# A change to a kernel

A Trainium2 kernel in raw Bass for eight cores. Each change is traced through the code before it is run; then its result is given, and at the end why.

## The inputs

From the reference program:

~~~python
kernel_name = 'mk_xattn_seq_d2_seqx_r8_2a8e5c'
~~~

The reference program's inputs, by name, type and shape, before any split over the cores:

~~~text
x: float32 [128, 64, 128]
ctx_768: float32 [128, 64, 96]
mask_BxS2_if1: int32 [128, 64]
L0_xattn_wq1: float32 [1024, 128]
L0_xattn_wk1: float32 [1024, 128]
L0_xattn_wv1: float32 [1024, 128]
L0_xattn_wo1: float32 [128, 1024]
L0_xattn_bo1: float32 [128]
L0_xattn_wq2: float32 [1024, 128]
L0_xattn_wk2: float32 [1024, 96]
L0_xattn_wv2: float32 [1024, 96]
L0_xattn_wo2: float32 [128, 1024]
L0_xattn_bo2: float32 [128]
L0_xattn_w_geglu: float32 [1024, 128]
L0_xattn_b_geglu: float32 [1024]
L0_xattn_w_ffout: float32 [128, 512]
L0_xattn_b_ffout: float32 [128]
L0_xattn_ln1_g: float32 [128]
L0_xattn_ln1_b: float32 [128]
L0_xattn_ln2_g: float32 [128]
L0_xattn_ln2_b: float32 [128]
L0_xattn_ln3_g: float32 [128]
L0_xattn_ln3_b: float32 [128]
L1_xattn_Wq: float32 [128, 1024]
L1_xattn_Wk: float32 [96, 1024]
L1_xattn_Wv: float32 [96, 1024]
L1_xattn_Wo: float32 [1024, 128]
L1_xattn_gamma: float32 [128]
L1_xattn_beta: float32 [128]
~~~

## The kernel

This version passes the check below. Parts that the changes do not touch are left out, as marked.

~~~python
from contextlib import ExitStack
import numpy as np
import concourse.bass as bass
from concourse import mybir
from concourse.alu_op_type import AluOpType as ALU
F32 = mybir.dt.float32
F32R = mybir.dt.float32r
I32 = mybir.dt.int32
ACT = mybir.ActivationFunctionType
AX_X = mybir.AxisListType.X
NCORES = 8
P = 128
ALL_NB, SEQ, D = 128, 64, 128
NB = ALL_NB // NCORES
CD = 96
BPG = 4
TOK = BPG * SEQ
TPG = TOK // P
NG = NB // BPG
ROWS = NB * SEQ
TILES = ROWS // P
FF = 4 * D
FC = FF // P
EPS = 1e-5
MASKED = -1e30
WARM_UP = 10
MASK_STEPS = 7
HALF = 512
class Attn:
    def __init__(self, name, first, heads, kw, ctx, scale):
        self.name, self.first, self.heads, self.kw, self.ctx, self.scale = name, first, heads, kw, ctx, scale
        self.narrow = heads == 16
        self.fills = ([0, 1], [2, 3], [4, 5], [6, 7]) if self.narrow else ([], [0, 1], [2], [3])
        self.wide = heads * SEQ
SELF = Attn("self", 0, 16, D, False, 64 ** -0.5)
CROSS = Attn("cross", NG, 16, CD, True, 64 ** -0.5)
LAST = Attn("last", 2 * NG, 8, CD, True, 128 ** -0.5)
STEPS = range(-2, LAST.first + NG + 2)
NARROW_UNITS = 2 * LAST.first
UNITS = 2 * (LAST.first + NG)
def attn(v):
    for a in (SELF, CROSS, LAST):
        if a.first <= v < a.first + NG:
            return a
    return None
def group(v):
    return v - attn(v).first
def unit_attn(u):
    return attn(u // 2) if 0 <= u < UNITS else None
def narrow(u):
    return 0 <= u < NARROW_UNITS
def scored(v, s):
    if s % 2 or not attn(v):
        return []
    if not attn(v + 1):
        return [2 * v, 2 * v + 1] if s == 0 else []
    return [2 * v + s // 2]
def scores_total(u):
    return 4 * min(u + 1, NARROW_UNITS) + 2 * max(u + 1 - NARROW_UNITS, 0)
def pv_total(u):
    return 4 * (u + 1)
FFN_NORM, END_NORM = 2 * NG, 3 * NG
def norm_slots(m):
    if m < FFN_NORM:
        return (m - 2, 0), (m - 2, 1)
    ready = m - FFN_NORM + CROSS.first + 1 if m < END_NORM else m - END_NORM + LAST.first + 1
    return (ready, 3), (ready + 1, 0)
NORMS = range(END_NORM + NG)
STATS_AT = {norm_slots(m)[0]: m for m in NORMS}
ROWS_AT = {norm_slots(m)[1]: m for m in NORMS}
ONES_AT = {(LAST.first - 1, 2): 0, (LAST.first, 2): 1}
BIAS_AT = {(0, 0): 0, (0, 1): 1} | {(m - 2, 2): m for m in range(2, END_NORM)}
def norm_group(m):
    return m % NG
FOLDS = {(4, 0): [("fold_qk", 0), ("fold_qk", 1)], (5, 0): [("fold_last", 0), ("fold_last", 1)]}
def ffn_group(v):
    f = v - CROSS.first - 2
    return f if 0 <= f < NG else None
def fills(v, s):
    return [("query", v + 1, k) for k in attn(v + 1).fills[s]] if attn(v + 1) else []
def turns(u):
    return [("turn", u, h) for h in range(2 if narrow(u) else 1)] if unit_attn(u) else []
def first_half(v, s):
    f = ffn_group(v)
    uses = fills(v, s) + turns(2 * v + s // 2 - 1) + FOLDS.get((v, s), [])
    if s == 2 and f is not None:
        uses += [("gate", f, 0), ("gate", f, 1)]
    if s == 0 and attn(v + 1) is LAST:
        uses.append(("head", v + 1))
    return uses
def second_half(v, s):
    u, f, q = 2 * v + s // 2, ffn_group(v), fills(v, s)
    val = [("value", u, h) for h in range(2)] if unit_attn(u) else []
    uses = q[0:1] + val[0:1]
    if s == 1 and f is not None:
        uses.append(("ffn_head", f))
    uses += q[1:2] + val[1:2]
    if s == 3 and f is not None:
        uses += [("up", f, 0), ("up", f, 1)]
    if s == 3 and attn(v + 2) in (SELF, CROSS):
        uses.append(("head", v + 2))
    if narrow(u - 2):
        uses.append(("proj", u - 2))
    if s == 3 and f is not None:
        uses.append(("down", f))
    return uses
SPLIT_USES = ("head", "ffn_head", "fold_qk", "fold_last")
BANKS = 4
RING = {}
HIGHS = {}
for _v in STEPS:
    for _s in range(4):
        for _u in second_half(_v, _s) if _s % 2 else first_half(_v, _s):
            RING[_u] = len(RING)
            if _u[0] in SPLIT_USES:
                HIGHS[_u] = len(HIGHS)
SELF_SPLITS = [("q", 0), ("k", 0), ("q", 1), ("k", 1), ("v", 0), ("v", 1)]
SPLITS = {(0, 0): ("ctx", 0), (0, 1): ("ctx", 1), (0, 2): ("q", 0), (0, 3): ("k", 0), (1, 0): ("q", 1), (1, 1): ("k", 1),
          (1, 3): ("v", 0), (2, 1): ("v", 1), (3, 1): ("wg", 0), (3, 2): ("wg", 1)}
SPLIT_AT = {job: n for n, job in enumerate(SPLITS.values())}
PART = {"q": 0, "k": 8, "v": 16}
def on_act(use):
    if use[0] == "query":
        return use[2] % 2 == 0 or (attn(use[1]).narrow and use[1] > 0)
    if use[0] == "turn":
        return not narrow(use[1])
    return use[0] == "value"
def matmul3(pe, out, w, v):
    (w_hi, w_lo), (v_hi, v_lo) = w, v
    pe.matmul(out, w_lo, v_hi, start=True, stop=False)
    pe.matmul(out, w_hi, v_lo, start=False, stop=False)
    return pe.matmul(out, w_hi, v_hi, start=False, stop=True)
def wait(eng, sem, value):
    if value > 0:
        eng.wait_ge(sem, value)
VECS = ("L0_xattn_ln2_g", "L0_xattn_ln2_b", "L0_xattn_ln3_g", "L0_xattn_ln3_b", "L1_xattn_gamma", "L1_xattn_beta",
        "L0_xattn_bo1", "L0_xattn_bo2", "L0_xattn_b_ffout")
def build(nc, t, out):
    with ExitStack() as stack:
        def sb(name, shape, dt=F32):
            return stack.enter_context(nc.sbuf_tensor(name, shape, dt))
        def sem(name):
            return stack.enter_context(nc.semaphore(name))
        def hi_lo(name, shape):
            return [sb(f"{name}_{n}", shape, F32R) for n in ("hi", "lo")]
        ps_s = stack.enter_context(nc.psum_tensor("ps_s", [P, 2 * HALF], F32))
        ps_o = stack.enter_context(nc.psum_tensor("ps_o", [P, 2 * HALF], F32))
        ps_ring = [stack.enter_context(nc.psum_tensor(f"ps_ring{i}", [P, HALF], F32)) for i in range(BANKS)]
        x = sb("x_rows", [P, TILES, D])
        ident = sb("ident", [P, P])
        qk = sb("qk", [P, 2, 8, 2 * TOK])
        yt = qk[:].rearrange("p n k t -> p n (k t)")[:, :, 0:BPG * HALF].rearrange("p n (b c) -> p n b c", b=BPG)
        vt = sb("vt", [P, 2, 2 * HALF])
# ... lines 154 to 164 left out
        moments = sb("moments", [P, TPG, 2])
        rstd = sb("rstd", [P, TPG])
# ... lines 167 to 175 left out
        mask_i = sb("mask_i", [P, ROWS], I32)[CD:CD + 1, :]
        hidden = sb("hidden", [P, FC, TOK])
        gate_t = sb("gate_t", [P, FC, TOK])
        orow = sb("orow", [P, 2, TPG, D])
        w_split = {a.name: hi_lo(f"w_{a.name}", [P, 24, P]) for a in (SELF, CROSS)}
        wo_t = {a.name: sb(f"wo_{a.name}", [P, 8, D]) for a in (SELF, CROSS)}
        fold_qk = hi_lo("fold_qk", [P, LAST.heads, CD])
        wg_t = [w[:, 0:8, :] for w in w_split["self"]]
        fold_vo = [w[:, 8:16, :] for w in w_split["self"]]
        wf_t = sb("wf_t", [P, FC, P])
        ln1 = sb("ln1", [P, 2, D])
        vecs = sb("vecs", [P, len(VECS), D])
        cols = sb("cols", [P, 2 * FC])
        raw_a, raw_b = sb("raw_a", [P, 24 * P]), sb("raw_b", [P, 24 * P])
        def views(buf, *parts):
            found, at = [], 0
            for rows, k, n in parts:
                found.append(buf[0:rows, at:at + k * n].rearrange("p (k n) -> p k n", k=k))
                at += k * n
            return found
        raw_self = raw_a[:, :].rearrange("p (k n) -> p k n", k=24)
        raw_cross = raw_b[:, :].rearrange("p (k n) -> p k n", k=24)
        wq_last, wk_last, wv_last = views(raw_a, (P, 8, P), (P, 8, CD), (P, 8, CD))
        wo_last, wg_raw = views(raw_b, (P, 8, P), (P, 8, P))
        def gain_bias(m):
            if m < NG:
                return ln1[:, 0, :], ln1[:, 1, :]
            at = {1: 0, 2: 2, 3: 4}[m // NG]
            return vecs[:, at, :], vecs[:, at + 1, :]
        def out_bias(m):
            return vecs[:, 6 + m // NG, :]
        x_first, x_second, x_rest = sem("x_first"), sem("x_second"), sem("x_rest")
        ln1_loaded, vecs_loaded, mask_loaded, ctx_loaded = sem("ln1_loaded"), sem("vecs_loaded"), sem("mask_loaded"), sem("ctx_loaded")
        self_loaded = [sem(f"self_loaded{i}") for i in range(3)]
        wo_loaded, cross_loaded = sem("wo_loaded"), sem("cross_loaded")
        last_loaded, ffn_loaded = sem("last_loaded"), sem("ffn_loaded")
        out_sent = [sem("out_sent0"), sem("out_sent1")]
        ident_ready, const_ready, mask_step = sem("ident_ready"), sem("const_ready"), sem("mask_step")
        ones_ready = sem("ones_ready")
        self_high, self_low = sem("self_high"), sem("self_low")
        split_high, split_low = sem("split_high"), sem("split_low")
        ring_done, ring_high = sem("ring_done"), sem("ring_high")
        ring_free = [sem(f"ring_free{i}") for i in range(BANKS)]
        scores_done, max_done, shifted, exp_done = sem("scores_done"), sem("max_done"), sem("shifted"), sem("exp_done")
        sum_done, recip_done, prob_ready = sem("sum_done"), sem("recip_done"), sem("prob_ready")
        pv_done, ot_copied = sem("pv_done"), sem("ot_copied")
        half_added, resid_done = sem("half_added"), sem("resid_done")
        stat, var_ready, scaled_ready, rstd_ready = sem("stat"), sem("var_ready"), sem("scaled_ready"), sem("rstd_ready")
        centred, rows_ready, biased = sem("centred"), sem("rows_ready"), sem("biased")
        def ring_bank(use):
            return ps_ring[RING[use] % BANKS]
        def ring_release(use):
            return ring_free[RING[use] % BANKS]
        def ring_filled(eng, use):
            eng.wait_ge(ring_done, RING[use] + 1)
        def ring_empty(eng, use):
            wait(eng, ring_release(use), RING[use] // BANKS)
        def ring_read(eng, uses):
            for bank in range(BANKS):
                found = [RING[u] // BANKS for u in uses if RING[u] % BANKS == bank]
                if found:
                    eng.wait_ge(ring_free[bank], max(found) + 1)
        def tokens(v, batch, n):
            return slice(group(v) * TOK + batch * SEQ, group(v) * TOK + (batch + n) * SEQ)
        def rows_of(g):
            return x[:, g * TPG:(g + 1) * TPG, :]
        def flat(rows):
            return rows.rearrange("p t d -> p (t d)")
        def split_job(job):
            name, c = job
            if name == "ctx":
                part = slice(512 * c, 512 * c + 512)
                return kt[0:CD, part], ct[0][0:CD, part], ct[1][0:CD, part]
            if name == "wg":
                return (w[:, 4 * c:4 * c + 4, :] for w in (wg_raw, *wg_t))
            at, rows = PART[name] + 4 * c, P if name == "q" else CD
            return (w[0:rows, at:at + 4, :] for w in (raw_cross, *w_split["cross"]))
        def self_split(n):
            name, c = SELF_SPLITS[n]
            at = PART[name] + 4 * c
            return (w[:, at:at + 4, :] for w in (raw_self, *w_split["self"]))
        def fold_parts(use):
            kind, c = use
            bank = ring_bank(use)
            if kind == "fold_qk":
                ps = bank[:, 0:4 * CD].rearrange("p (k r) -> p k r", k=4)
                mm = [(ps[:, k, :], wq_last[:, 4 * c + k, :], wk_last[:, 4 * c + k, :]) for k in range(4)]
                return ps, mm, [w[:, 4 * c:4 * c + 4, :] for w in fold_qk]
            ps = bank[0:CD, :].rearrange("p (k r) -> p k r", k=4)
            mm = [(ps[:, k, :], wv_last[:, 4 * c + k, :], wo_last[:, 4 * c + k, :]) for k in range(4)]
            return ps, mm, [w[0:CD, 4 * c:4 * c + 4, :] for w in fold_vo]
        def head_parts(use):
            ps = ring_bank(use)[:, 0:TOK]
            if use[0] == "ffn_head":
                return ps, [f[:, :] for f in fxt]
            return ps, [f[:, use[1] % 2, :] for f in xt]
        LAST_FOLDS = [(n, c) for n in ("fold_qk", "fold_last") for c in range(2)]
        block = stack.enter_context(nc.Block())
        @block.sync
        def _(sp):
            xr = t["x"].rearrange("b s d -> (b s) d").rearrange("(t p) d -> p t d", p=P)
            orows = out.rearrange("b s d -> (b s) d").rearrange("(t p) d -> p t d", p=P)
            def chunks(name, c=0, n=8):
                return t[name].rearrange("p (k n) -> p k n", k=8)[:, c:c + n, :]
            sp.dma_start(rows_of(0), xr[:, 0:TPG, :]).then_inc(x_first, 16)
            sp.dma_start(flat(ln1[:]), t["ln1"].to_broadcast([P, 2 * D])).then_inc(ln1_loaded, 16)
            for c in range(2):
                for name, at in (("wq1", 0), ("wk1", 8)):
                    sp.dma_start(raw_self[:, at + 4 * c:at + 4 * c + 4, :], chunks(name, 4 * c, 4)).then_inc(self_loaded[c], 16)
            sp.dma_start(rows_of(1), xr[:, TPG:2 * TPG, :]).then_inc(x_second, 16)
            sp.dma_start(raw_self[:, 16:24, :], chunks("wv1")).then_inc(self_loaded[2], 16)
            sp.dma_start(x[:, 2 * TPG:TILES, :], xr[:, 2 * TPG:TILES, :]).then_inc(x_rest, 16)
            sp.dma_start(kt[0:CD, :], t["ctx"]).then_inc(ctx_loaded, 16)
            sp.dma_start(flat(vecs[:]), t["vecs"].to_broadcast([P, len(VECS) * D])).then_inc(vecs_loaded, 16)
            sp.dma_start(wo_t["self"][:, :, :], chunks("wo1")).then_inc(wo_loaded, 16)
            for name, at, rows in (("wq2", 0, P), ("wk2", 8, CD), ("wv2", 16, CD)):
                sp.dma_start(raw_cross[0:rows, at:at + 8, :], chunks(name)).then_inc(cross_loaded, 16)
            sp.dma_start(wo_t["cross"][:, :, :], chunks("wo2")).then_inc(wo_loaded, 16)
            for e in range(2):
                sp.dma_start(mask_h[64 * e:64 * e + 64, :, :],
                             t["mask"].rearrange("(t e) s -> e t s", e=2)[e:e + 1].to_broadcast([64, TILES, SEQ]))\
                    .then_inc(mask_loaded, 16)
            sp.dma_start(mask_i, t["mask"].rearrange("(a b) s -> a (b s)", a=1)).then_inc(mask_loaded, 16)
            sp.dma_start(cols[:, :], t["b_geglu"]).then_inc(ffn_loaded, 16)
            sp.dma_start(wf_t[:, :, :], t["w_ffout"].rearrange("p (k n) -> p k n", k=FC)).then_inc(ffn_loaded, 16)
            sp.wait_ge(self_low, len(SELF_SPLITS))
            for dst, name in ((wq_last, "wq3"), (wk_last, "wk3"), (wv_last, "wv3")):
                sp.dma_start(dst, chunks(name)).then_inc(last_loaded, 16)
            sp.wait_ge(split_low, SPLIT_AT[("v", 1)] + 1)
            for dst, name in ((wg_raw, "w_geglu"), (wo_last, "wo3")):
                sp.dma_start(dst, chunks(name)).then_inc(last_loaded, 16)
            for g in range(NG):
                sp.wait_ge(rows_ready, END_NORM + g + 1)
                sp.dma_start(orows[:, g * TPG:(g + 1) * TPG, :], orow[:, g % 2, :, :]).then_inc(out_sent[g % 2], 16)
            for p in range(2):
                sp.wait_ge(out_sent[p], 16 * (NG // 2))
        @block.tensor
        def _(pe):
            pe.wait_ge(ident_ready, 2)
            for _ in range(WARM_UP):
                pe.matmul(ps_o[:, 0:P], ident[:, :], ident[:, :], start=True, stop=True)
            def head(use):
                ring_empty(pe, use)
                if use[0] == "ffn_head":
                    m = FFN_NORM + use[1]
                elif attn(use[1]) is LAST:
                    ring_read(pe, [("down", group(use[1]))])
                    m = None
                else:
                    m = use[1]
                if m is not None:
                    pe.wait_ge(rows_ready, m + 1)
                for k in range(TPG):
                    src = xrow[:, m % 2, k, :] if m is not None else x[:, group(use[1]) * TPG + k, :]
                    last = pe.transpose(ring_bank(use)[:, k * P:(k + 1) * P], src, ident[:, :])
                last.then_inc(ring_done, 1)
            def fold(use):
                pe.wait_ge(last_loaded, 16 * 5)
                ring_empty(pe, use)
                for o, w, v in fold_parts(use)[1]:
                    last = pe.matmul(o, w, v, start=True, stop=True)
                last.then_inc(ring_done, 1)
            def gate_or_up(use):
                kind, f, i = use
                if kind == "gate":
                    ring_read(pe, [("ffn_head", f)])
                    if f == 0:
                        pe.wait_ge(split_low, SPLIT_AT[("wg", 1)] + 1)
                ring_empty(pe, use)
                for j in range(2):
                    c = 2 * i + j + (FC if kind == "gate" else 0)
                    last = matmul3(pe, ring_bank(use)[:, j * TOK:(j + 1) * TOK], [w[:, c, :] for w in wg_t],
                                   [f_[:, :] for f_ in fxt])
                last.then_inc(ring_done, 1)
            def down(use):
                f = use[1]
                if f == 0:
                    pe.wait_ge(ffn_loaded, 32)
                ring_read(pe, [("up", f, 0), ("up", f, 1)])
                ring_empty(pe, use)
                for k in range(TPG):
                    for c in range(FC):
                        last = pe.matmul(ring_bank(use)[:, k * D:(k + 1) * D], hidden[:, c, k * P:(k + 1) * P],
                                         wf_t[:, c, :], start=(c == 0), stop=(c == FC - 1))
                last.then_inc(ring_done, 1)
            def queries(use):
                _, v, k = use
                a = attn(v)
                ring_empty(pe, use)
                if k == 0:
                    ring_read(pe, [("head", v)])
                if v == SELF.first and k in (0, 4):
                    pe.wait_ge(self_low, 2 if k == 0 else 4)
                if v == CROSS.first and k == 0:
                    pe.wait_ge(split_low, SPLIT_AT[("k", 1)] + 1)
                if v == LAST.first and k == 0:
                    ring_read(pe, LAST_FOLDS)
                rows = [f[:, v % 2, :] for f in xt]
                keys = [f[0:CD, tokens(v, 0, BPG)] for f in ct] if a.ctx else rows
                for j in range(2):
                    if a.narrow:
# ... lines 377 to 382 left out
            def scores(u):
# ... lines 384 to 387 left out
                if narrow(u):
                    wait(pe, shifted, u)
                    for m in range(4):
                        for e in range(2):
                            for c in range(2):
                                for r in range(2):
# ... lines 394 to 397 left out
                                    if (m, e) == (3, 1):
                                        mm.then_inc(scores_done, 1)
                    return
                wait(pe, shifted, max(u - 1, NARROW_UNITS))
# ... lines 402 to 404 left out
                for m in range(4):
                    for e in range(2):
                        for c in range(2):
# ... lines 408 to 410 left out
                            if (m, e) == (3, 1):
                                mm.then_inc(scores_done, 1)
            def turn(use):
                _, u, h = use
                pe.wait_ge(prob_ready, u + 1)
                ring_empty(pe, use)
                for m in range(4):
                    at = h * HALF + m * P
                    last = pe.transpose(ring_bank(use)[:, m * P:(m + 1) * P], prob[:, u % 2, at:at + P], ident[:, :])
                last.then_inc(ring_done, 1)
            def values(use):
                _, u, h = use
                v, p = divmod(u, 2)
                a = attn(v)
                if u == 2 * SELF.first and h == 0:
                    pe.wait_ge(self_low, len(SELF_SPLITS))
                if u == 2 * CROSS.first and h == 0:
                    pe.wait_ge(split_low, SPLIT_AT[("v", 1)] + 1)
                ring_empty(pe, use)
                if a.ctx:
                    keys = [f[0:CD, tokens(v, 2 * p, 2)] for f in ct]
                else:
                    keys = [f[:, v % 2, p * P:(p + 1) * P] for f in xt]
                w = [w[0:a.kw, PART["v"] + 4 * h:PART["v"] + 4 * h + 4, :] for w in w_split[a.name]] if a.narrow else \
                    [w[0:a.kw, 4 * h:4 * h + 4, :] for w in fold_vo]
                matmul3(pe, ring_bank(use)[:, :], keys, [x_.rearrange("e k d -> e (k d)") for x_ in w]).then_inc(ring_done, 1)
# ... lines 437 to 464 left out
            def project(use):
                u = use[1]
                a = unit_attn(u)
                if u in (2 * SELF.first, 2 * CROSS.first):
                    pe.wait_ge(wo_loaded, 16 if a is SELF else 32)
                pe.wait_ge(ot_copied, u + 1)
                ring_empty(pe, use)
                for j in range(8):
                    last = pe.matmul(ring_bank(use)[:, 0:D], ot[:, j, :], wo_t[a.name][:, j, :], start=(j == 0), stop=(j == 7))
                last.then_inc(ring_done, 1)
            for v in STEPS:
                f = ffn_group(v)
                for s in range(4):
# ... lines 478 to 512 left out
                    if unit_attn(u - 1):
                        heads_out(u - 1)
        def queries_out(eng, copy, use):
            _, v, k = use
            a, par = attn(v), v % 2
            ring_filled(eng, use)
            if a.narrow:
                copy(qk[:, par, k, :], ring_bank(use)[:, :]).then_inc(ring_release(use), 1)
            else:
                copy(yt[0:a.kw, par, :, 2 * k * SEQ:(2 * k + 2) * SEQ].rearrange("p b (h i) -> p b h i", h=2),
                     ring_bank(use)[0:a.kw, :].rearrange("p (h b i) -> p b h i", h=2, b=BPG)).then_inc(ring_release(use), 1)
        def turn_out(eng, copy, use):
            _, u, h = use
            ring_filled(eng, use)
            if u >= 2:
                eng.wait_ge(pv_done, pv_total(u - 2))
            copy(pt[:, u % 2, h * HALF:(h + 1) * HALF], ring_bank(use)[:, :]).then_inc(ring_release(use), 1)
        def values_out(eng, copy, use):
            _, u, h = use
            ring_filled(eng, use)
            if u >= 2:
                eng.wait_ge(pv_done, pv_total(u - 2))
            copy(vt[:, u % 2, h * HALF:(h + 1) * HALF], ring_bank(use)[:, :]).then_inc(ring_release(use), 1)
        @block.scalar
        def _(act):
            def copy(dst, src):
                return act.activation(dst, src, ACT.Copy)
            def high(use):
                ps, (hi, _) = head_parts(use) if "head" in use[0] else fold_parts(use)[::2]
                ring_filled(act, use)
                copy(hi, ps).then_inc(ring_high, 1)
            def gates(use):
                _, f, i = use
                ring_filled(act, use)
                if i == 0 and f == 0:
                    act.wait_ge(ffn_loaded, 32)
                if i == 0 and f > 0:
                    ring_read(act, [("up", f - 1, 0), ("up", f - 1, 1)])
                for j in range(2):
                    c = 2 * i + j
                    ins = act.activation(gate_t[:, c, :], ring_bank(use)[:, j * TOK:(j + 1) * TOK], ACT.Gelu,
                                         bias=cols[:, FC + c:FC + c + 1])
                ins.then_inc(ring_release(use), 1)
            def split_self(n):
                act.wait_ge(self_loaded[n // 2], 32 if n < 4 else 16)
                raw, hi, _ = self_split(n)
                copy(hi, raw).then_inc(self_high, 1)
            def exps(u):
                a = unit_attn(u)
                act.wait_ge(shifted, u + 1)
                p = prob[:, u % 2, 0:a.wide]
                act.activation(p, p, ACT.Exp, scale=a.scale).then_inc(exp_done, 1)
            def heads_copied(u):
                act.wait_ge(pv_done, pv_total(u))
                if u > 0:
                    ring_filled(act, ("proj", u - 1))
                copy(ot[:, :, :].rearrange("p j (e q) -> p e j q", e=2),
                     ps_o[:, :].rearrange("p (e j q) -> p e j q", e=2, j=8)).then_inc(ot_copied, 1)
            split_self(0)
            split_self(1)
            for v in STEPS:
                f = ffn_group(v)
                for s in range(4):
# ... lines 576 to 604 left out
                    if (v, s) == (-1, 1):
                        split_self(4)
                        split_self(5)
                    if (v, s) in SPLITS:
                        job = SPLITS[(v, s)]
                        loaded, total = {"ctx": (ctx_loaded, 1), "wg": (last_loaded, 5)}.get(job[0], (cross_loaded, 3))
                        act.wait_ge(loaded, 16 * total)
                        if job == ("wg", 0):
                            ring_filled(act, ("query", CROSS.first - 1, 7))
                        raw, hi, _ = split_job(job)
                        copy(hi, raw).then_inc(split_high, 1)
        @block.vector
        def _(dve):
            def copy(dst, src):
                return dve.tensor_copy(dst, src)
            def low(use):
                ps, (hi, lo) = head_parts(use) if "head" in use[0] else fold_parts(use)[::2]
                dve.wait_ge(ring_high, HIGHS[use] + 1)
                dve.tensor_tensor(lo, ps, hi, ALU.subtract).then_inc(ring_release(use), 1)
            def norm_stats(m):
                rows = rows_of(norm_group(m)) if m < END_NORM else orow[:, m % 2, :, :]
                if m == 0:
                    dve.wait_ge(x_first, 16)
                elif m == 1:
                    dve.wait_ge(x_second, 16)
                elif m == 2:
                    dve.wait_ge(x_rest, 16)
                elif m >= END_NORM:
                    dve.wait_ge(resid_done, m - END_NORM + 1)
                elif m >= NG:
                    ring_read(dve, [("proj", 2 * (m - NG)), ("proj", 2 * (m - NG) + 1)])
                for k in range(TPG):
                    dve.bn_stats(stats[:, k, :], rows[:, k, :]).then_inc(stat, 1)
                dve.wait_ge(stat, (TPG + 1) * m + TPG)
                dve.memset(carrier[:], 0.0).then_inc(stat, 1)
                for k in range(TPG):
                    ins = dve.bn_aggr(moments[:, k, :], stats[:, k, :])
                ins.then_inc(var_ready, 1)
            def norm_rows(m):
                src = rows_of(norm_group(m)) if m < END_NORM else orow[:, m % 2, :, :]
                dst = xrow[:, m % 2, :, :] if m < END_NORM else src
                if 2 <= m < END_NORM:
                    ring_filled(dve, ("head", m - 2) if m - 2 < FFN_NORM else ("ffn_head", m - 2 - FFN_NORM))
                gain, bias = gain_bias(m)
                if m == 0:
                    dve.wait_ge(ln1_loaded, 16)
                elif m == NG:
                    dve.wait_ge(vecs_loaded, 16)
                dve.wait_ge(var_ready, m + 1)
                for k in range(TPG):
                    ins = dve.scalar_tensor_tensor(out=dst[:, k, :], in0=src[:, k, :], scalar=moments[:, k, 0:1], in1=gain,
                                                   op0=ALU.subtract, op1=ALU.mult)
                ins.then_inc(centred, 1)
                dve.wait_ge(centred, m + 1)
                dve.wait_ge(rstd_ready, m + 1)
                for k in range(TPG):
                    ins = dve.scalar_tensor_tensor(out=dst[:, k, :], in0=dst[:, k, :], scalar=rstd[:, k:k + 1], in1=bias,
                                                   op0=ALU.mult, op1=ALU.add)
                ins.then_inc(rows_ready, 1)
            def residual(use):
                u = use[1]
                ring_filled(dve, use)
                dve.wait_ge(biased, u // 2 + 1)
                xs = x[:, 2 * group(u // 2) + u % 2, :]
                dve.tensor_tensor(xs, ring_bank(use)[:, 0:D], xs, ALU.add).then_inc(ring_release(use), 1)
            def last_residual(v):
                g = group(v)
                dve.wait_ge(pv_done, pv_total(2 * v + 1))
                ring_read(dve, [("down", g)])
                wait(dve, out_sent[g % 2], 16 * (g // 2))
                for c in range(2):
                    for e in range(2):
# ... lines 677 to 680 left out
                        if c == 0:
                            ins.then_inc(half_added, 1)
                    if c == 0:
                        dve.wait_ge(half_added, 2 * g + 2)
                ins.then_inc(resid_done, 1)
            def products(use):
                _, f, i = use
                ring_read(dve, [("gate", f, i)])
                ring_filled(dve, use)
                if i == 0 and f > 0:
                    ring_filled(dve, ("down", f - 1))
                for j in range(2):
                    c = 2 * i + j
                    ins = dve.scalar_tensor_tensor(out=hidden[:, c, :], in0=ring_bank(use)[:, j * TOK:(j + 1) * TOK],
                                                   scalar=cols[:, c:c + 1], in1=gate_t[:, c, :], op0=ALU.add, op1=ALU.mult)
                ins.then_inc(ring_release(use), 1)
            def add_down(use):
                f = use[1]
                ring_filled(dve, use)
                dve.wait_ge(biased, FFN_NORM + f + 1)
                xs = flat(rows_of(f))
                dve.tensor_tensor(xs, ring_bank(use)[:, 0:TOK], xs, ALU.add).then_inc(ring_release(use), 1)
            def split_self(n):
                raw, hi, lo = self_split(n)
                dve.wait_ge(self_high, n + 1)
                dve.tensor_tensor(lo, raw, hi, ALU.subtract).then_inc(self_low, 1)
            def mask_rows():
                dve.wait_ge(mask_loaded, 48)
                dve.wait_ge(ctx_loaded, 16)
                dve.tensor_scalar(kt[CD:CD + 1, :], mask_i, 0.0, MASKED, ALU.is_equal, ALU.mult).then_inc(mask_step, 1)
                dve.tensor_scalar(has_key[:], mask_h, 0.0, None, ALU.not_equal).then_inc(mask_step, 1)
                dve.wait_ge(mask_step, 2)
                dve.tensor_reduce(any_key[:], has_key[:], AX_X, ALU.max).then_inc(mask_step, 1)
                dve.wait_ge(mask_step, 3)
                dve.tensor_scalar(last_eps[:], any_key[:], 0.0, -3e38, ALU.is_equal, ALU.mult).then_inc(mask_step, 1)
                dve.wait_ge(mask_step, 4)
                dve.tensor_scalar(row_eps[:], last_eps[:], 10.0, None, ALU.mult).then_inc(mask_step, 1)
                dve.wait_ge(mask_step, 5)
                dve.tensor_tensor(last_eps[:], row_eps[:], row_eps[:], ALU.subtract).then_inc(mask_step, 1)
                dve.wait_ge(mask_step, 6)
                dve.tensor_scalar(row_eps[:], last_eps[:], EPS, None, ALU.add).then_inc(mask_step, 1)
            def heads_of(u, buf):
                a = unit_attn(u)
                return buf[:, u % 2, 0:a.wide].rearrange("p (q j) -> p q j", j=SEQ), smax[:, u % 2, 0:a.heads], ssum[:, u % 2, 0:a.heads]
            def shift(u):
                a = unit_attn(u)
                p, top, _ = heads_of(u, prob)
                ps = ps_s[:, :] if a.narrow else ps_s[:, u % 2 * HALF:(u % 2 + 1) * HALF]
                ps = ps.rearrange("p (q j) -> p q j", j=SEQ)
                dve.wait_ge(scores_done, scores_total(u))
                dve.tensor_reduce(top, ps, AX_X, ALU.max).then_inc(max_done, 1)
                dve.wait_ge(max_done, u + 1)
                if u >= 2:
                    ring_filled(dve, turns(u - 2)[-1])
                dve.tensor_tensor(p, ps, top.unsqueeze(2).to_broadcast([P, a.heads, SEQ]), ALU.subtract).then_inc(shifted, 1)
            def sums(u):
                p, _, total = heads_of(u, prob)
                dve.wait_ge(exp_done, u + 1)
                dve.tensor_reduce(total, p, AX_X, ALU.add).then_inc(sum_done, 1)
                dve.wait_ge(sum_done, u + 1)
                dve.reciprocal(total, total).then_inc(recip_done, 1)
# ... lines 742 to 789 left out
        def _(pool):
# ... lines 791 to 795 left out
            def root(m):
                pool.wait_ge(var_ready, m + 1)
                if m == END_NORM:
                    pool.wait_ge(mask_step, MASK_STEPS)
                g = norm_group(m)
                e = eps[:] if m < END_NORM else row_eps[:, g * TPG:(g + 1) * TPG]
                pool.tensor_tensor(varp[:], moments[:, :, 1], e, ALU.add).then_inc(scaled_ready, 1)
                pool.wait_ge(scaled_ready, m + 1)
                pool.tensor_tensor(rstd[:], varp[:], mhalf[:], ALU.pow).then_inc(rstd_ready, 1)
            def add_bias(m):
                if m == 0:
                    pool.wait_ge(vecs_loaded, 16)
                pool.wait_ge(rows_ready, m + 1)
                xs = rows_of(norm_group(m))
                pool.tensor_tensor(xs, xs, out_bias(m).unsqueeze(1).to_broadcast([P, TPG, D]), ALU.add).then_inc(biased, 1)
            def weigh(u):
                a = unit_attn(u)
                pool.wait_ge(recip_done, u + 1)
                p = prob[:, u % 2, 0:a.wide].rearrange("p (q j) -> p q j", j=SEQ)
                pool.tensor_tensor(p, p, ssum[:, u % 2, 0:a.heads].unsqueeze(2).to_broadcast([P, a.heads, SEQ]),
                                   ALU.mult).then_inc(prob_ready, 1)
            for v in STEPS:
                for s in range(4):
# ... lines 819 to 824 left out
                    if (v, s) in SPLITS:
                        raw, hi, lo = split_job(SPLITS[(v, s)])
                        pool.wait_ge(split_high, SPLIT_AT[SPLITS[(v, s)]] + 1)
                        pool.tensor_tensor(lo, raw, hi, ALU.subtract).then_inc(split_low, 1)
                    if (v, s) in ONES_AT:
                        k = ONES_AT[(v, s)]
                        pool.wait_ge(scores_done, scores_total(2 * (LAST.first - 2 + k) + 1))
                        pool.wait_ge(biased, v + 3)
                        pool.memset(yt[CD:CD + 1, k, :, 0:LAST.heads * SEQ], 1.0).then_inc(ones_ready, 1)
                        pool.wait_ge(ones_ready, k + 1)
def kernel(**inputs):
    import concourse.bacc as bacc
    from concourse.bass_utils import run_bass_kernel_spmd
    def whole(name):
        return np.asarray(inputs[name])
    def rows_in_chunks(w):
        return w.reshape(-1, P, w.shape[1]).transpose(1, 0, 2).reshape(P, -1)
    l0 = lambda name: whole(f"L0_xattn_{name}")
    l1 = lambda name: whole(f"L1_xattn_{name}")
    weights = {
        "wq1": l0("wq1").T, "wk1": l0("wk1").T, "wv1": l0("wv1").T, "wo1": rows_in_chunks(l0("wo1").T),
        "wq2": l0("wq2").T, "wk2": l0("wk2").T, "wv2": l0("wv2").T, "wo2": rows_in_chunks(l0("wo2").T),
        "wq3": rows_in_chunks(l1("Wq").T), "wk3": rows_in_chunks(l1("Wk").T), "wv3": rows_in_chunks(l1("Wv").T),
        "wo3": rows_in_chunks(l1("Wo")),
        "w_geglu": l0("w_geglu").T, "w_ffout": rows_in_chunks(l0("w_ffout").T), "b_geglu": l0("b_geglu").reshape(-1, P).T,
        "ln1": np.concatenate([l0("ln1_g"), l0("ln1_b")])[None], "vecs": np.concatenate([whole(n) for n in VECS])[None],
    }
    maps = []
    for c in range(NCORES):
        mine = slice(c * NB, (c + 1) * NB)
        split = {"x": whole("x")[mine], "ctx": whole("ctx_768")[mine].reshape(ROWS, CD).T, "mask": whole("mask_BxS2_if1")[mine]}
        maps.append({f"in_{k}": np.ascontiguousarray(a) for k, a in (weights | split).items()})
    nc = bacc.Bacc("TRN2", target_bir_lowering=False)
    handles = {k[3:]: nc.dram_tensor(k, a.shape, mybir.dt.from_np(a.dtype), kind="ExternalInput").ap() for k, a in maps[0].items()}
    out = nc.dram_tensor("out_rows", (NB, SEQ, D), F32, kind="ExternalOutput").ap()
    build(nc, handles, out)
    r = run_bass_kernel_spmd(nc, maps, core_ids=list(range(NCORES)))
    return np.concatenate([r.results[c]["out_rows"] for c in range(NCORES)], axis=0)
~~~

## The check

Each version is built for the chip and then run in the instruction-level simulator with its race detector on. The run must end, and the outputs must be finite and agree with the reference within bounds. A version can fail by a data race, a semaphore race, a deadlock, NaN or inf, wrong values, a read of memory that it has not written, or a refusal by the build. The simulator fills memory that was never written with NaN and refuses most reads of bytes that still belong to an earlier tile. The race detector takes semaphore waits and drains, with what follows from them, as order. Queue order serves between TensorE's matmuls and transposes, except in the row-tile case below; on another engine it does not order a compute instruction's write after an earlier compute instruction's read, whatever the distance. It also counts as data races, when nothing orders them, two engines on one PSUM bank and 32-partition quadrant, reads included; two matmuls from different row tiles of one tiling mode into one bank and quadrant; and two Pool instructions in which different Q7 cores both read or both write the same 16 partitions, the cores being counted from each operand's start partition. A wait on an engine's compute instruction covers its earlier compute instructions. Most reads of SBUF or PSUM bytes last written under another tensor's name are refused, padding included.

## Change 1, to the kernel above

~~~diff
--- before.py
+++ after.py
@@ -115,8 +115,8 @@
             if _u[0] in SPLIT_USES:
                 HIGHS[_u] = len(HIGHS)
 SELF_SPLITS = [("q", 0), ("k", 0), ("q", 1), ("k", 1), ("v", 0), ("v", 1)]
-SPLITS = {(0, 0): ("ctx", 0), (0, 1): ("ctx", 1), (0, 2): ("q", 0), (0, 3): ("k", 0), (1, 0): ("q", 1), (1, 1): ("k", 1),
-          (1, 3): ("v", 0), (2, 1): ("v", 1), (3, 1): ("wg", 0), (3, 2): ("wg", 1)}
+SPLITS = {(0, 3): ("ctx", 0), (1, 0): ("ctx", 1), (1, 1): ("q", 0), (1, 2): ("k", 0), (1, 3): ("q", 1), (2, 0): ("k", 1),
+          (2, 1): ("v", 0), (2, 3): ("v", 1), (3, 1): ("wg", 0), (3, 2): ("wg", 1)}
 SPLIT_AT = {job: n for n, job in enumerate(SPLITS.values())}
 PART = {"q": 0, "k": 8, "v": 16}
 def on_act(use):
@@ -133,8 +133,8 @@
 def wait(eng, sem, value):
     if value > 0:
         eng.wait_ge(sem, value)
-VECS = ("L0_xattn_ln2_g", "L0_xattn_ln2_b", "L0_xattn_ln3_g", "L0_xattn_ln3_b", "L1_xattn_gamma", "L1_xattn_beta",
-        "L0_xattn_bo1", "L0_xattn_bo2", "L0_xattn_b_ffout")
+VECS = ("L1_xattn_gamma", "L1_xattn_beta", "L0_xattn_bo1", "L0_xattn_bo2", "L0_xattn_b_ffout")
+NORM_COLS = ("ln1_g", "ln1_b", "ln2_g", "ln2_b", "ln3_g", "ln3_b")
 def build(nc, t, out):
     with ExitStack() as stack:
         def sb(name, shape, dt=F32):
@@ -183,7 +183,8 @@
         wg_t = [w[:, 0:8, :] for w in w_split["self"]]
         fold_vo = [w[:, 8:16, :] for w in w_split["self"]]
         wf_t = sb("wf_t", [P, FC, P])
-        ln1 = sb("ln1", [P, 2, D])
+        norm_cols = sb("norm_cols", [P, len(NORM_COLS)])
+        turned = sb("turned", [P, TOK])
         vecs = sb("vecs", [P, len(VECS), D])
         cols = sb("cols", [P, 2 * FC])
         raw_a, raw_b = sb("raw_a", [P, 24 * P]), sb("raw_b", [P, 24 * P])
@@ -197,15 +198,18 @@
         raw_cross = raw_b[:, :].rearrange("p (k n) -> p k n", k=24)
         wq_last, wk_last, wv_last = views(raw_a, (P, 8, P), (P, 8, CD), (P, 8, CD))
         wo_last, wg_raw = views(raw_b, (P, 8, P), (P, 8, P))
-        def gain_bias(m):
-            if m < NG:
-                return ln1[:, 0, :], ln1[:, 1, :]
-            at = {1: 0, 2: 2, 3: 4}[m // NG]
-            return vecs[:, at, :], vecs[:, at + 1, :]
+        def normed(use):
+            if use[0] == "ffn_head":
+                return FFN_NORM + use[1]
+            return None if attn(use[1]) is LAST else use[1]
+        def scale_shift(m):
+            at = 2 * (m // NG)
+            return norm_cols[:, at:at + 1], norm_cols[:, at + 1:at + 2]
         def out_bias(m):
-            return vecs[:, 6 + m // NG, :]
+            return vecs[:, 2 + m // NG, :]
         x_first, x_second, x_rest = sem("x_first"), sem("x_second"), sem("x_rest")
-        ln1_loaded, vecs_loaded, mask_loaded, ctx_loaded = sem("ln1_loaded"), sem("vecs_loaded"), sem("mask_loaded"), sem("ctx_loaded")
+        cols_loaded, vecs_loaded, mask_loaded, ctx_loaded = sem("cols_loaded"), sem("vecs_loaded"), sem("mask_loaded"), sem("ctx_loaded")
+        turned_ready = sem("turned_ready")
         self_loaded = [sem(f"self_loaded{i}") for i in range(3)]
         wo_loaded, cross_loaded = sem("wo_loaded"), sem("cross_loaded")
         last_loaded, ffn_loaded = sem("last_loaded"), sem("ffn_loaded")
@@ -278,18 +282,21 @@
             def chunks(name, c=0, n=8):
                 return t[name].rearrange("p (k n) -> p k n", k=8)[:, c:c + n, :]
             sp.dma_start(rows_of(0), xr[:, 0:TPG, :]).then_inc(x_first, 16)
-            sp.dma_start(flat(ln1[:]), t["ln1"].to_broadcast([P, 2 * D])).then_inc(ln1_loaded, 16)
             for c in range(2):
                 for name, at in (("wq1", 0), ("wk1", 8)):
                     sp.dma_start(raw_self[:, at + 4 * c:at + 4 * c + 4, :], chunks(name, 4 * c, 4)).then_inc(self_loaded[c], 16)
+                if c == 0:
+                    sp.dma_start(norm_cols[:, :], t["norm_cols"]).then_inc(cols_loaded, 16)
             sp.dma_start(rows_of(1), xr[:, TPG:2 * TPG, :]).then_inc(x_second, 16)
             sp.dma_start(raw_self[:, 16:24, :], chunks("wv1")).then_inc(self_loaded[2], 16)
             sp.dma_start(x[:, 2 * TPG:TILES, :], xr[:, 2 * TPG:TILES, :]).then_inc(x_rest, 16)
+            sp.dma_start(flat(vecs[:]), t["vecs"]).then_inc(vecs_loaded, 16)
+            sp.dma_start(wo_t["self"][:, :, :], chunks("wo1")).then_inc(wo_loaded, 16)
+            sp.wait_ge(scores_done, scores_total(0))
             sp.dma_start(kt[0:CD, :], t["ctx"]).then_inc(ctx_loaded, 16)
-            sp.dma_start(flat(vecs[:]), t["vecs"].to_broadcast([P, len(VECS) * D])).then_inc(vecs_loaded, 16)
-            sp.dma_start(wo_t["self"][:, :, :], chunks("wo1")).then_inc(wo_loaded, 16)
             for name, at, rows in (("wq2", 0, P), ("wk2", 8, CD), ("wv2", 16, CD)):
                 sp.dma_start(raw_cross[0:rows, at:at + 8, :], chunks(name)).then_inc(cross_loaded, 16)
+            sp.wait_ge(scores_done, scores_total(2))
             sp.dma_start(wo_t["cross"][:, :, :], chunks("wo2")).then_inc(wo_loaded, 16)
             for e in range(2):
                 sp.dma_start(mask_h[64 * e:64 * e + 64, :, :],
@@ -298,6 +305,7 @@
             sp.dma_start(mask_i, t["mask"].rearrange("(a b) s -> a (b s)", a=1)).then_inc(mask_loaded, 16)
             sp.dma_start(cols[:, :], t["b_geglu"]).then_inc(ffn_loaded, 16)
             sp.dma_start(wf_t[:, :, :], t["w_ffout"].rearrange("p (k n) -> p k n", k=FC)).then_inc(ffn_loaded, 16)
+            sp.wait_ge(scores_done, scores_total(4))
             sp.wait_ge(self_low, len(SELF_SPLITS))
             for dst, name in ((wq_last, "wq3"), (wk_last, "wk3"), (wv_last, "wv3")):
                 sp.dma_start(dst, chunks(name)).then_inc(last_loaded, 16)
@@ -540,7 +548,14 @@
             def high(use):
                 ps, (hi, _) = head_parts(use) if "head" in use[0] else fold_parts(use)[::2]
                 ring_filled(act, use)
-                copy(hi, ps).then_inc(ring_high, 1)
+                m = normed(use) if "head" in use[0] else None
+                if m is None:
+                    copy(hi, ps).then_inc(ring_high, 1)
+                    return
+                if m == 0:
+                    act.wait_ge(cols_loaded, 16)
+                scale, shift = scale_shift(m)
+                act.activation(hi, ps, ACT.Identity, bias=shift, scale=scale).then_inc(ring_high, 1)
             def gates(use):
                 _, f, i = use
                 ring_filled(act, use)
@@ -619,8 +634,19 @@
                 return dve.tensor_copy(dst, src)
             def low(use):
                 ps, (hi, lo) = head_parts(use) if "head" in use[0] else fold_parts(use)[::2]
+                m = normed(use) if "head" in use[0] else None
+                if m is None:
+                    dve.wait_ge(ring_high, HIGHS[use] + 1)
+                    dve.tensor_tensor(lo, ps, hi, ALU.subtract).then_inc(ring_release(use), 1)
+                    return
+                if m == 0:
+                    dve.wait_ge(cols_loaded, 16)
+                ring_filled(dve, use)
+                scale, shift = scale_shift(m)
+                dve.tensor_scalar(turned[:], ps, scale, shift, ALU.mult, ALU.add).then_inc(turned_ready, 1)
+                dve.wait_ge(turned_ready, m + 1)
                 dve.wait_ge(ring_high, HIGHS[use] + 1)
-                dve.tensor_tensor(lo, ps, hi, ALU.subtract).then_inc(ring_release(use), 1)
+                dve.tensor_tensor(lo, turned[:], hi, ALU.subtract).then_inc(ring_release(use), 1)
             def norm_stats(m):
                 rows = rows_of(norm_group(m)) if m < END_NORM else orow[:, m % 2, :, :]
                 if m == 0:
@@ -645,20 +671,21 @@
                 dst = xrow[:, m % 2, :, :] if m < END_NORM else src
                 if 2 <= m < END_NORM:
                     ring_filled(dve, ("head", m - 2) if m - 2 < FFN_NORM else ("ffn_head", m - 2 - FFN_NORM))
-                gain, bias = gain_bias(m)
-                if m == 0:
-                    dve.wait_ge(ln1_loaded, 16)
-                elif m == NG:
-                    dve.wait_ge(vecs_loaded, 16)
                 dve.wait_ge(var_ready, m + 1)
+                if m < END_NORM:
+                    dve.wait_ge(rstd_ready, m + 1)
+                    for k in range(TPG):
+                        ins = dve.tensor_scalar(dst[:, k, :], src[:, k, :], moments[:, k, 0:1], rstd[:, k:k + 1], ALU.subtract, ALU.mult)
+                    ins.then_inc(rows_ready, 1)
+                    return
                 for k in range(TPG):
-                    ins = dve.scalar_tensor_tensor(out=dst[:, k, :], in0=src[:, k, :], scalar=moments[:, k, 0:1], in1=gain,
+                    ins = dve.scalar_tensor_tensor(out=dst[:, k, :], in0=src[:, k, :], scalar=moments[:, k, 0:1], in1=vecs[:, 0, :],
                                                    op0=ALU.subtract, op1=ALU.mult)
                 ins.then_inc(centred, 1)
-                dve.wait_ge(centred, m + 1)
+                dve.wait_ge(centred, m - END_NORM + 1)
                 dve.wait_ge(rstd_ready, m + 1)
                 for k in range(TPG):
-                    ins = dve.scalar_tensor_tensor(out=dst[:, k, :], in0=dst[:, k, :], scalar=rstd[:, k:k + 1], in1=bias,
+                    ins = dve.scalar_tensor_tensor(out=dst[:, k, :], in0=dst[:, k, :], scalar=rstd[:, k:k + 1], in1=vecs[:, 1, :],
                                                    op0=ALU.mult, op1=ALU.add)
                 ins.then_inc(rows_ready, 1)
             def residual(use):
@@ -847,7 +874,8 @@
         "wq3": rows_in_chunks(l1("Wq").T), "wk3": rows_in_chunks(l1("Wk").T), "wv3": rows_in_chunks(l1("Wv").T),
         "wo3": rows_in_chunks(l1("Wo")),
         "w_geglu": l0("w_geglu").T, "w_ffout": rows_in_chunks(l0("w_ffout").T), "b_geglu": l0("b_geglu").reshape(-1, P).T,
-        "ln1": np.concatenate([l0("ln1_g"), l0("ln1_b")])[None], "vecs": np.concatenate([whole(n) for n in VECS])[None],
+        "norm_cols": np.stack([l0(n) for n in NORM_COLS], axis=1),
+        "vecs": np.broadcast_to(np.concatenate([whole(n) for n in VECS])[None], (P, len(VECS) * D)),
     }
     maps = []
     for c in range(NCORES):
~~~

### Trace

1. Hunks in order.
- `SPLITS`: the same ten jobs; the first eight move to (0,3)…(2,3), and `wg` stays at (3,1) and (3,2).
- `VECS` loses four entries; `NORM_COLS` is new, with six names.
- Buffers: `ln1` goes. `norm_cols` [128, 6] and `turned` [128, 256] fp32 come. `vecs` shrinks from 9 to 5 rows.
- `gain_bias` becomes `normed` and `scale_shift`; `out_bias` index becomes 2 + m // NG.
- Semaphores: `ln1_loaded` becomes `cols_loaded`; `turned_ready` is added.
- SP: the `norm_cols` load, `vecs` without broadcast, and three waits on `scores_done` before the ctx, wo2/mask and last-layer loads.
- ACT `high`: an Identity activation with pointer scale and bias on normed heads.
- DVE `low`: an affine from PSUM into `turned`, then a subtract from `turned`.
- DVE `norm_rows`: one `tensor_scalar` for m < END_NORM; the waits on `ln1_loaded` and `vecs_loaded` go; the `centred` count is rebased.
- Host: `norm_cols` is stacked, `vecs` is broadcast.

2. Constants: NB = 16, NG = 4, TOK = 256, TPG = 2, CROSS.first = 4, LAST.first = 8, FFN_NORM = 8, END_NORM = 12. Per partition, 1024 + 2048 bytes leave and 1024 + 24 bytes come, so space shrinks.

3. `SPLITS` order. Insertion order is still ctx0, ctx1, q0, k0, q1, k1, v0, v1, wg0, wg1, so each `SPLIT_AT` value is unchanged. Queries for v = 4 are first filled at (3,0) and wait for `SPLIT_AT[("k", 1)] + 1` = 6; job 5 now stands at (2,0). Value units from 8 need 8 jobs, and the eighth is at (2,3). ACT and Pool both walk the dictionary in slot order, so `split_high` and `split_low` still count the same jobs. This order holds.

4. Can the SP waits close a cycle? `scores_total(0)` = 4, `scores_total(2)` = 12 and `scores_total(4)` = 20. Unit 0 is scored at (0,0), unit 2 at (1,0), unit 4 at (2,0). Unit 0 needs x, the self weights and `norm_cols`, all issued before the first wait. ACT asks for `ctx_loaded` at (0,3) and for `cross_loaded` 48 at (1,1), both behind the first wait only. `wg` at (3,1) asks for `last_loaded` 80. SP reaches those loads after unit 4 is scored and `split_low` has reached 8, which is (2,3) work. No cycle in the printed lines. `mask_rows` waits for `mask_loaded` 48, now behind 12 increments of `scores_done`, and its call site is left out. A call before the shifts of units 0 and 1 would block, but this cannot be settled from the page and is not guessed.

5. Vectors. The index in `out_bias`: 2, 3, 4 for m // 4 = 0, 1, 2 gives bo1, bo2, b_ffout. `scale_shift`: at = 0, 2, 4 gives the ln1, ln2, ln3 gain and bias columns. A head transpose puts feature d on the partition, so a [128, 1] column per feature is the right form. The DMA source of `vecs` is [128, 640], matching 5 × 128. These values agree.

6. Removed waits. DVE now reads `vecs[:, 0, :]` from m = 12 on with no direct wait on `vecs_loaded`. Pool's `add_bias(0)` waits for it and then increments `biased`; DVE's `residual` waits `biased` ≥ 1 long before m = 12. The load is ordered through Pool.
`centred` now increments only for m = 12…15, and the wait is m − 12 + 1 = 1…4, so the count fits.
For m < 12 the single `tensor_scalar` waits for `var_ready` and `rstd_ready` first, so both scalars are complete. Its two pointer scalars are both fp32 and so share a dtype, as the Trainium skill requires of one Vector instruction.

7. `turned` bookkeeping. Heads m = 0…7 come from slots (m−2, 3), and `ffn_head` 0…3 from (6,1) to (9,1), giving m = 8…11. LAST heads return early. So the nth normed `low` has m = n, and `turned_ready` ≥ m + 1 is exact, provided DVE drains uses in ring order.
Is the rewrite of `turned` by m + 1 ordered after the read by m? A later `norm_stats` issues `bn_stats` and waits on `stat`; a wait on DVE's own later instruction covers the earlier subtract. For m = 0, stats(1) comes at (-1,0), between the two head slots. That closes, as far as the printed slots show.

8. The new first read in `low`. Formerly DVE did
`dve.wait_ge(ring_high, HIGHS[use] + 1)`
before touching `ps`. Now it does
`ring_filled(dve, use)` and then `dve.tensor_scalar(turned[:], ps, scale, shift, ALU.mult, ALU.add)`,
and the `ring_high` wait comes only after that instruction.
ACT does `ring_filled(act, use)` and `act.activation(hi, ps, ACT.Identity, …).then_inc(ring_high, 1)`.
Question: does anything order these two reads of one bank?

9. Run it for m = 0. Use ("head", 0) arises at (-2,3). PE writes columns 0…255 of one `ps_ring` bank on all 128 partitions, and `last.then_inc(ring_done, 1)` fires. Both engines wait for the same value, `RING[use] + 1`. At m = 0 both also wait for `cols_loaded` ≥ 16, a DMA count that orders neither after the other. ACT then reads the bank in `activation`; DVE reads the same bank in `tensor_scalar`. ACT's only increment is `ring_high`, which DVE consults later. DVE's `turned_ready` is never waited on by ACT. `ring_release` comes from the subtract, after both. No path leads from one read to the other in either direction.

10. Do both really touch PSUM in the same quadrants? `head_parts` returns `ring_bank(use)[:, 0:TOK]`, a PSUM view, for both; all four quadrants are shared. The Trainium skill's PSUM page says that two engines on one bank and quadrant at once collide, ScalarE-read with VectorE-read included. The check counts such a pair as a data race.

11. A middle trip, m = 5: `HIGHS` and `RING` differ, but the waits have the same shape. The last, m = 11 (`ffn_head` 3): the same lines, with PSUM read by ACT and DVE after `ring_done` only. The LAST heads and the folds keep the old wait and stay ordered. So the pair occurs twelve times, first at the start of the kernel.

12. Remaining legality. `turned` is SBUF, and each new Vector instruction has one PSUM tensor input or none. The subtract takes `turned` and `hi`, both starting at partition 0. Activation with pointer scale and bias is allowed. `hi` comes from ACT's affine and `turned` from DVE's; any rounding difference goes into `lo`, so values stay close.

13. Weighing. The unordered pair of reads on the ring bank of ("head", 0) is certain on every schedule and is met before any of the moved loads matters. The possible block through the unseen `mask_rows` call site is only conceivable, and later. The forecast is a data race of the PSUM bank kind between ACT's `activation` and DVE's `tensor_scalar`.

Verdict before the run: it fails with a data race (chance of passing: 4 in 100).

### Result

The version failed with a data race.

~~~text
PsumBankConflict: PSUM bank conflict (core 0): Activation READ(ps_ring0) and the earlier DVE READ(ps_ring0) both use PSUM bank 4, partitions 0-31, and nothing orders them: the earlier instruction is DVE instruction #12 and engine Activation is only synchronized with DVE instructions through #9.
Prior Instruction I-3522 : DVE TensorScalarPtr wait:S[ring_done]>=1 out=[dt.float32@turned_set:[[256, 128], [1, 256]]] in=[dt.float32@ps_ring0_set:[[512, 128], [1, 256]], dt.float32@norm_cols_set:[[6, 128], [1, 1]], dt.float32@norm_cols_set+1:[[6, 128], [1, 1]]] op0=AluOpType.mult reverse0=False op1=AluOpType.add reverse1=False apply_transpose=False is_tensor_scalar_addr=False is_scalar_tensor_tensor=False is_tensor_tensor_scan=False negate_second_output=False  update:S[turned_ready]++1
Current Instruction I-3007 : ACT Activation wait:S[cols_loaded]>=16 out=[dt.float32r@xt_hi_set:[[512, 128], [1, 256]]] in=[dt.float32@ps_ring0_set:[[512, 128], [1, 256]], dt.float32@norm_cols_set+1:[[6, 128], [1, 1]], dt.float32@norm_cols_set:[[6, 128], [1, 1]], 0] func=ActivationFunctionType.Identity  update:S[ring_high]++1
~~~

## Trying a fix

Steps 8 to 10 found this fault: DVE #12 is the TensorScalarPtr gated by ring_done>=1, I-3007 the Activation behind cols_loaded>=16, both reading ps_ring0 (bank 4). DVE's ring_high wait must precede its first bank read; it also covers ring_done.

~~~diff
--- before.py
+++ after.py
@@ -642,9 +642,8 @@
                 if m == 0:
                     dve.wait_ge(cols_loaded, 16)
-                ring_filled(dve, use)
+                dve.wait_ge(ring_high, HIGHS[use] + 1)
                 scale, shift = scale_shift(m)
                 dve.tensor_scalar(turned[:], ps, scale, shift, ALU.mult, ALU.add).then_inc(turned_ready, 1)
                 dve.wait_ge(turned_ready, m + 1)
-                dve.wait_ge(ring_high, HIGHS[use] + 1)
                 dve.tensor_tensor(lo, turned[:], hi, ALU.subtract).then_inc(ring_release(use), 1)
             def norm_stats(m):
~~~

ACT raises ring_high on completing its read, so all twelve DVE reads now follow it. ACT never waits for turned_ready, and DVE already needed ring_high in this function, so no cycle or count is added. The risk left is a fault hidden behind the first: the unseen mask_rows call may block on the delayed mask_loaded, or the reuse of turned may lack order. Neither looks likely. Chance of passing: 86 in 100.

The patched version passed the check.

The run confirms that the moved wait closes the race and that no second fault stood behind it; it does not try the patched version on a chip. The patch cures the fault. It gives up the overlap of ACT's affine with DVE's, which the shared bank forbids, and leaves the rest of the change as it was. An ACT wait for `turned_ready` at `m + 1` before its `activation` would order the two reads the other way, so the "must" in the try is too strong; this was not tested.

## Why change 1 failed

The deciding rule is in the check and in the Trainium skill's PSUM page: two engines on one bank and quadrant must be ordered, reads included. The page measured ScalarE-read against VectorE-read on trn2: error status 1004 and mostly wrong data. Before the change, the `ring_high` wait stood ahead of the only PSUM read in `low`. Both engines are released by the same `ring_done` increment, so a chip is at risk too (not run).

The trace in hindsight. Steps 8 to 10 hold and decide the case. Recounted and agreeing: 4, 12 and 20 for `scores_total`, job 5 at (2,0), twelve normed heads, `last_loaded` 80.

Step 4 left a possible block open because the call site of `mask_rows` is not printed. The patched version keeps the three SP waits and ends, so that doubt named no fault. Step 7 leans partly on the unprinted order of DVE calls; the patched version keeps `turned`, its count and its reuse, and passes, so the run bears that step out. Steps 3, 5 and 6 concern lines that the patch leaves alone, and the same run supports them.

To carry over. When a subtract that waited for another engine's copy is split so that a new instruction reads the PSUM bank first, check that the new read is still ordered against the other engine's, by that wait moved ahead of it or by a wait in the other direction: two engines reading one bank and quadrant need an order just as a write and a read do.
